# A change to a kernel

A Trainium2 kernel in Tile for eight cores. Each change is traced through the code before it is run; then its result is given, and at the end why.

## The inputs

From the reference program:

~~~python
kernel_name = 'mk_audio_tower_d1_tok_audfeat512_r4_466a31'
~~~

The reference program's inputs, by name, type and shape, before any split over the cores:

~~~text
x: bfloat16 [8, 750, 128]
L0_tok_W1: bfloat16 [128, 512]
L0_tok_b1: bfloat16 [512]
L0_tok_W2: bfloat16 [512, 512]
L0_tok_b2: bfloat16 [512]
L0_tok_W3: bfloat16 [512, 1]
L0_tok_b3: bfloat16 [1]
L0_attn_norm_w: bfloat16 [1, 1, 128]
L0_attn_w_qkv: bfloat16 [128, 1536]
L0_attn_mem_kv: bfloat16 [2, 8, 64, 8]
L0_attn_w_out: bfloat16 [512, 128]
L0_attn_b_out: bfloat16 [128]
L0_attn_out_norm_w: bfloat16 [1, 1, 128]
L0_ffn_switch_w: bfloat16 [16, 128]
L0_ffn_switch_b: bfloat16 [16]
L0_ffn_expert_w: bfloat16 [16, 128, 128]
L0_ffn_expert_b: bfloat16 [16, 128]
~~~

## The kernel

This version passes the check below.

~~~python
import numpy as np
import ml_dtypes
import concourse.bass as bass
import concourse.tile as tile
from concourse import mybir
from concourse.libnrt import PhysicalAddress, get_dma_mask_from_physical, logical_to_physical_core_id
F32 = mybir.dt.float32
BF16 = mybir.dt.bfloat16
AF = mybir.ActivationFunctionType
OP = mybir.AluOpType
AX = mybir.AxisListType
T, C, H, G, E = 750, 128, 512, 375, 16
NJ, NI, P = 6, 3, 125
CAP = 225.0
LN2 = float(np.log(2.0))
ALL = ("core_a", "core_b", "hbm")
ENG = 8
FOLD = 5
def _to_rank0(arm):
    dst = logical_to_physical_core_id(arm.logical - arm.logical % 8, arm.node_id_4, trn_type="TRN2")
    free = get_dma_mask_from_physical(arm.pa.phys, dst)
    engines = [e for e in range(16) if free >> e & 1][-ENG:]
    assert len(engines) == ENG and dst // 8 == arm.pa.phys // 8
    return PhysicalAddress.from_phys(dst), sum(1 << e for e in engines)
def input_shard_spec():
    return {"x": (ALL, None, None)}
def _consts():
    bf = ml_dtypes.bfloat16
    k = np.arange(128)
    ident = np.eye(128)
    tstrict = (k[:, None] < k[None, :]).astype(np.float64)
    tincl = (k[:, None] <= k[None, :]).astype(np.float64)
    e8t = np.stack([(2 * m + k[:, None] // 64 == np.arange(8)[None, :]) for m in range(4)], axis=1).reshape(128, 32)
    e8 = np.zeros((128, 512))
    e8[0:8] = np.arange(512)[None, :] // 64 == np.arange(8)[:, None]
    ones = np.ones((128, 128))
    rev = np.broadcast_to(np.concatenate([15.0 - np.arange(E), 3.0 - np.arange(E) // 4]), (128, 2 * E))
    tok = FOLD * (k % (P // FOLD)) + k // (P // FOLD)
    tperm = (tok[:, None] < tok[None, :]).astype(np.float64)
    cb = np.concatenate([tstrict, tincl, ones, ones / 128.0, 8.0 * e8t, e8, rev, -ident, tperm], axis=1).astype(bf)
    r = np.arange(8)
    before = (r[None, :, None] < r[:, None, None]) * np.ones((1, 1, 128))
    return cb, before.astype(np.float32).reshape(64, 128)
def kernel(tc, ins, outs):
    nc = tc.nc
    x = ins["x"]
    out = outs[0]
    cbn, befn = _consts()
    cb_d = nc.inline_tensor(cbn, name="cbf")
    bef_d = nc.inline_tensor(befn, name="cbef")
    ET = mybir.EngineType
    order = {ET.PE, ET.Activation, ET.DVE, ET.SP, ET.Pool}
    with tc.sbuf_pool(name="const", bufs=1) as cp, tc.sbuf_pool(name="work", bufs=1) as wp, tc.manual_schedule(engines=order):
        def sb(shape, dt, name):
            return wp.tile(shape, dt, name=name)
        nc.scalar.preload_act_table_set("gelu_and_others")
        xs = cp.tile([P, NJ, C], BF16, name="xs")
        xv = x[0].rearrange("(p j) c -> p j c", j=NJ)
        nc.sync.dma_start(out=xs[:, 0:3], in_=xv[:, 0:3])
        diag = sb([128, 128], F32, "diag")
        nc.gpsimd.iota(diag[:], pattern=[[-1, 128]], base=0, channel_multiplier=1, allow_small_or_imprecise_dtypes=True)
        b1r = cp.tile([4, 128], BF16, name="b1r")
        nc.gpsimd.dma_start(out=b1r[:], in_=ins["L0_tok_b1"].rearrange("(a b) -> a b", a=4))
        w1 = cp.tile([C, H], BF16, name="w1")
        nc.scalar.dma_start(out=w1[:], in_=ins["L0_tok_W1"][:])
        nc.sync.dma_start(out=xs[:, 3:6], in_=xv[:, 3:6])
        w2 = cp.tile([128, 4, H], BF16, name="w2")
        w2v = ins["L0_tok_W2"].rearrange("(k p) n -> p k n", p=128)
        nc.sync.dma_start(out=w2[:, 0:2], in_=w2v[:, 0:2])
        nc.sync.dma_start(out=w2[:, 2:4], in_=w2v[:, 2:4])
        smA = cp.tile([8, 128], BF16, name="smA")
        nc.scalar.dma_start(out=smA[0:4], in_=ins["L0_tok_b2"].rearrange("(a b) -> a b", a=4))
        nc.sync.dma_start(out=smA[4:8], in_=ins["L0_tok_W3"].rearrange("(a b) o -> a (b o)", a=4))
        warm = sb([128, 512], BF16, "warm")
        nc.vector.memset(warm[:], 0.0)
        identt = cp.tile([128, 128], BF16, name="identt")
        nc.vector.tensor_scalar(out=identt[:], in0=diag[:], scalar1=0.0, scalar2=None, op0=OP.is_equal)
        ident = identt[:]
        xsh = cp.tile([P, 1, C], BF16, name="xsh")
        nc.vector.memset(xsh[:], 0.0)
        nc.gpsimd.dma_start(out=xsh[0:P - 1], in_=x[0, NJ:].rearrange("(p j) c -> p j c", j=NJ)[:, 0:1])
        cb = cp.tile([128, cbn.shape[1]], BF16, name="cb")
        nc.sync.dma_start(out=cb[:], in_=cb_d[:])
        smB = cp.tile([17, 128], BF16, name="smB")
        nc.gpsimd.dma_start(out=smB[0:1], in_=ins["L0_attn_norm_w"][0])
        nc.gpsimd.dma_start(out=smB[1:17], in_=ins["L0_ffn_switch_w"][:])
        b3 = cp.tile([P, 1], BF16, name="b3")
        nc.gpsimd.dma_start(out=b3[:], in_=ins["L0_tok_b3"].rearrange("(a o) -> a o", a=1).broadcast_to([P, 1]))
        wqkv = cp.tile([C, 1536], BF16, name="wqkv")
        nc.sync.dma_start(out=wqkv[:], in_=ins["L0_attn_w_qkv"][:])
        mem = cp.tile([128, 2, 4, 8], BF16, name="mem")
        nc.gpsimd.dma_start(out=mem[:], in_=ins["L0_attn_mem_kv"].rearrange("t (m h) c n -> (h c) t m n", h=2))
        wout = cp.tile([128, 4, C], BF16, name="wout")
        nc.sync.dma_start(out=wout[:], in_=ins["L0_attn_w_out"].rearrange("(m p) o -> p m o", p=128))
        wob = cp.tile([128, C], BF16, name="wob")
        nc.gpsimd.dma_start(out=wob[:], in_=ins["L0_attn_out_norm_w"][0].broadcast_to([128, C]))
        bout = cp.tile([128, C], BF16, name="bout")
        sbias = cp.tile([128, E], BF16, name="sbias")
        eb = cp.tile([128, C], BF16, name="eb")
        for t in (bout, sbias, eb):
            nc.vector.memset(t[:], 0.0)
        nc.gpsimd.dma_start(out=bout[0:1], in_=ins["L0_attn_b_out"].rearrange("(a o) -> a o", a=1))
        nc.gpsimd.dma_start(out=sbias[0:1], in_=ins["L0_ffn_switch_b"].rearrange("(a o) -> a o", a=1))
        nc.gpsimd.dma_start(out=eb[0:E], in_=ins["L0_ffn_expert_b"][:])
        ew = cp.tile([128, E, C], BF16, name="ew")
        nc.sync.dma_start(out=ew[:], in_=ins["L0_ffn_expert_w"].rearrange("e f d -> f e d"))
        pid = nc.sync.partition_id()
        bef = cp.tile([128, 128], F32, name="bef")
        nc.vector.memset(bef[:], 0.0)
        nc.sync.dma_start(out=bef[0:8], in_=bef_d[bass.ds(pid * 8, 8), :])
        tstr = cb[:, 0:128]
        tinc = cb[:, 128:256]
        ones = cb[:, 256:384]
        ones128 = cb[:, 384:512]
        e8t = cb[:, 512:544].rearrange("p (m h) -> p m h", m=4)
        e8 = cb[:, 544:1056]
        rev2 = cb[0:P, 1056:1088].rearrange("p (a e) -> p a e", a=2)
        rev = cb[0:P, 1056:1072]
        nident = cb[:, 1088:1216]
        tperm = cb[:, 1216:1344]
        ngv = sb([P, G], F32, "ngv")
        nc.gpsimd.iota(ngv[:], pattern=[[-P, NI], [-1, FOLD], [-FOLD, P // FOLD]], base=0, channel_multiplier=0, allow_small_or_imprecise_dtypes=True)
        tstr_f = sb([P, P], F32, "tstr_f")
        ones375_f = sb([P, P], F32, "ones375_f")
        nc.gpsimd.memset(ones375_f[:], 1.0 / 375.0)
        nc.gpsimd.tensor_copy(out=tstr_f[:], in_=tstr[0:P, 0:P])
        hb3 = sb([P, 1], F32, "hb3")
        nc.gpsimd.tensor_scalar(out=hb3[:], in0=b3[:], scalar1=0.5, scalar2=None, op0=OP.mult)
        eps5 = sb([P, 1], F32, "eps5")
        nc.gpsimd.memset(eps5[:], 1e-5)
        two = sb([128, 1], BF16, "two")
        nc.gpsimd.memset(two[:], float(NJ * P) / G)
        six = sb([P, 1], F32, "six")
        nc.gpsimd.iota(six[:], pattern=[[0, 1]], base=0, channel_multiplier=NJ, allow_small_or_imprecise_dtypes=True)
        onej = sb([P, NJ], F32, "onej")
        nc.gpsimd.memset(onej[:], 1.0)
        xn = sb([128, 384], BF16, "xn")
        nc.gpsimd.memset(xn[:], 0.0)
        mvp = sb([128, 4, 128], BF16, "mvp")
        nc.gpsimd.memset(mvp[:], 0.0)
        nc.gpsimd.tensor_copy(out=mvp[:, :, 119:127], in_=mem[:, 1])
        bd = sb([128, 4, 128], BF16, "bd")
        nc.gpsimd.memset(bd[:], 0.0)
        nqT = sb([128, G], BF16, "nqT")
        nc.gpsimd.memset(nqT[:], 0.0)
        rqA = sb([128, G], BF16, "rqA")
        nc.gpsimd.memset(rqA[:], 0.0)
        rqB = sb([128, G], BF16, "rqB")
        nc.gpsimd.memset(rqB[:], 0.0)
        every = [sb([P // FOLD, 8, FOLD, C], BF16, "every%d" % i) for i in range(NI)]
        ekT = sb([128, 4, 384], BF16, "ekT")
        nc.gpsimd.memset(ekT[:], 0.0)
        bow = sb([128, C], BF16, "bow")
        nc.gpsimd.tensor_tensor(out=bow[:], in0=bout[:], in1=wob[:], op=OP.mult)
        call = sb([128, E], F32, "call")
        nc.gpsimd.memset(call[:], 0.0)
        ohT = sb([128, NI, 128], BF16, "ohT")
        nc.gpsimd.memset(ohT[:], 0.0)
        xT = sb([C, NJ, P], BF16, "xT")
        b1T = sb([128, 4], F32, "b1T")
        b2T = sb([128, 4], F32, "b2T")
        w3T = sb([128, 4], BF16, "w3T")
        w3f = sb([128, 4], F32, "w3f")
        swT = sb([128, 16], BF16, "swT")
        nw = sb([128, 1], F32, "nw")
        h1 = sb([128, 4, 2, G], BF16, "h1")
        h2 = sb([128, 4, 2, G], BF16, "h2")
        xneg = sb([P, C], BF16, "xneg")
        xc = sb([P, NJ + 1, C], BF16, "xc")
        xcneg = sb([P, NJ, C], BF16, "xcneg")
        ewT = sb([128, E, C], BF16, "ewT")
        ewd = sb([128, 12, C], BF16, "ewd")
        mu = sb([P, NJ], F32, "mu")
        mu7 = sb([P, 1], F32, "mu7")
        wq2 = sb([C, 1536], BF16, "wq2")
        h2v = h2[:].rearrange("h k s q -> h k (s q)")
        rsum = sb([P, 1], F32, "rsum")
        acc = sb([128, G], F32, "acc")
        accb = sb([128, G], BF16, "accb")
        th = sb([P, NJ], F32, "th")
        with tc.psum_pool(name="ps1", bufs=1, reuse_waits="tile") as pp:
            def ring(name, shape=[128, 512], dt=F32):
                return pp.tile(shape, dt, name=name, tag="p", bufs=7)
            wps = ring("wps")
            def fill(n, w=512):
                for _ in range(n):
                    nc.tensor.matmul(wps[:, 0:w], lhsT=warm[:, 0:128], rhs=warm[:, 0:w], start=True, stop=True)
            xTf = xT[:].rearrange("c j p -> c (j p)")
            def xtr(s):
                xps = ring("xps%d" % s, [C, 3, 128], BF16)
                for j in range(3):
                    nc.tensor.transpose(xps[:, j, 0:P], xs[:, 3 * s + j, :], ident[0:P, 0:P])
                nc.vector.tensor_copy(out=xT[:, 3 * s:3 * s + 3], in_=xps[:, :, 0:P])
            def small(src, n, k):
                t = pp.tile([128, 32], BF16, name="sm%d" % k, tag="sm", bufs=1)
                nc.tensor.transpose(t[:, 0:n], src[:], ident[0:n, 0:n])
                return t
            def l1(m, s):
                hp = ring("hp%d%d" % (m, s))
                nc.tensor.matmul(hp[:, 0:G], lhsT=w1[:, m * 128:(m + 1) * 128], rhs=xTf[:, s * G:(s + 1) * G], start=True, stop=True)
                nc.scalar.activation(out=h1[:, m, s], in_=hp[:, 0:G], func=AF.Gelu, bias=b1T[:, m:m + 1])
            q = {}
            def l2(m, s, ks=range(4)):
                if (m, s) not in q:
                    q[m, s] = ring("hq%d%d" % (m, s))
                for k in ks:
                    nc.tensor.matmul(q[m, s][:, 0:G], lhsT=w2[:, k, m * 128:(m + 1) * 128], rhs=h1[:, k, s], start=(k == 0), stop=(k == 3))
            def g2(m, s):
                nc.scalar.activation(out=h2[:, m, s], in_=q[m, s][:, 0:G], func=AF.Gelu, bias=b2T[:, m:m + 1])
            fill(4)
            xtr(0)
            t = small(b1r, 4, 0)
            nc.vector.tensor_copy(out=b1T[:], in_=t[:, 0:4])
            l1(0, 0)
            l1(1, 0)
            xtr(1)
            l1(2, 0)
            l1(3, 0)
            l1(0, 1)
            l2(0, 0, (0, 1))
            l1(1, 1)
            l2(1, 0, (0, 1))
            l1(2, 1)
            l1(3, 1)
            t = small(smA, 8, 1)
            nc.vector.tensor_copy(out=b2T[:], in_=t[:, 0:4])
            nc.vector.tensor_copy(out=w3f[:], in_=t[:, 4:8])
            nc.vector.tensor_copy(out=w3T[:], in_=t[:, 4:8])
            nc.vector.tensor_reduce(out=mu[:], in_=xs[:], axis=AX.X, op=OP.add)
            nc.vector.tensor_scalar(out=mu[:], in0=mu[:], scalar1=1.0 / C, scalar2=None, op0=OP.mult)
            l2(0, 0, (2, 3))
            g2(0, 0)
            l2(1, 0, (2, 3))
            g2(1, 0)
            l2(2, 0)
            g2(2, 0)
            l2(3, 0)
            g2(3, 0)
            l2(0, 1)
            g2(0, 1)
            nc.vector.tensor_scalar(out=acc[:], in0=h2[:, 0, 0], scalar1=w3f[:, 0:1], scalar2=None, op0=OP.mult)
            for k in (1, 2, 3):
                nc.vector.scalar_tensor_tensor(out=accb[:] if k == 3 else acc[:], in0=h2[:, k, 0], scalar=w3f[:, k:k + 1], in1=acc[:], op0=OP.mult, op1=OP.add)
            for j in range(NJ):
                nc.vector.tensor_scalar(out=xc[:, j], in0=xs[:, j], scalar1=mu[:, j:j + 1], scalar2=None, op0=OP.subtract)
            nc.vector.tensor_reduce(out=mu7[:], in_=xsh[:], axis=AX.X, op=OP.add)
            nc.vector.tensor_scalar(out=mu7[:], in0=mu7[:], scalar1=1.0 / C, scalar2=None, op0=OP.mult)
            nc.vector.tensor_scalar(out=xc[:, NJ], in0=xsh[:, 0], scalar1=mu7[:], scalar2=None, op0=OP.subtract)
            nc.vector.tensor_scalar(out=xcneg[:], in0=xc[:, 1:], scalar1=-1.0, scalar2=None, op0=OP.mult)
            nc.vector.tensor_scalar(out=xneg[:], in0=xsh[:, 0], scalar1=-1.0, scalar2=None, op0=OP.mult)
            for m in (1, 2, 3):
                l2(m, 1)
                g2(m, 1)
            lp = ring("lp")
            for j in range(3):
                nc.tensor.matmul(lp[0:P, j:j + 1], lhsT=accb[:, j * P:(j + 1) * P], rhs=ones[:, 0:1], start=(j == 0), stop=True, skip_group_check=True)
            for k in range(4):
                for j in range(3, NJ):
                    nc.tensor.matmul(lp[0:P, j:j + 1], lhsT=h2v[:, k, j * P:(j + 1) * P], rhs=w3T[:, k:k + 1], start=False, stop=(k == 3), skip_group_check=True)
            nc.scalar.activation(out=th[:], in_=lp[0:P, 0:NJ], func=AF.Tanh, bias=hb3[:], scale=0.5, accum_out=rsum[:])
        pfx = sb([P, NJ], F32, "pfx")
        cs = sb([P, NJ], F32, "cs")
        rt = sb([P, 1], F32, "rt")
        fb = sb([P, NJ, G], BF16, "fb")
        fd = sb([P, NJ, G], BF16, "fd")
        hn = sb([P, NI, C], F32, "hn")
        sq = sb([128, G], BF16, "sq")
        rs = sb([128, G], F32, "rs")
        lnv = sb([128, G], F32, "lnv")
        negk = sb([128, 4], F32, "negk")
        negq = sb([P, NI, 8], BF16, "negq")
        ek = sb([128, 4, 3, 128], BF16, "ek")
        vb = sb([128, 3, 512], BF16, "vb")
        eq = sb([128, 4, G], BF16, "eq")
        qn = sb([128, 4, G], BF16, "qn")
        rqn = sb([P, NI, 8], BF16, "rqn")
        mm = sb([128, 4, C], BF16, "mm")
        mmw = sb([128, 4, C], BF16, "mmw")
        ksum = sb([128, 4], F32, "ksum")
        rk = sb([128, 4], F32, "rk")
        with tc.psum_pool(name="ps2", bufs=1, reuse_waits="tile") as pp:
            def bank(b, shape, dt=F32, name="t"):
                return pp.tile(shape, dt, name=name, tag="b%d" % b)
            def fill2(b, n):
                ft = bank(b, [128, 512], name="ft")
                for _ in range(n):
                    nc.tensor.matmul(ft[:], lhsT=warm[:, 0:128], rhs=warm[:], start=True, stop=True)
            tot = bank(2, [P, 2], name="tot")
            op_ = bank(4, [P, 2], name="op_")
            hps = bank(3, [128, 512], name="hps")
            nc.tensor.matmul(tot[:, 0:1], lhsT=ones128[:, 0:P], rhs=two[:], start=True, stop=False)
            fill2(0, 2)
            for t, w in ((op_, tstr_f), (tot, ones375_f)):
                nc.tensor.matmul(t[:, 0:1], lhsT=w[:], rhs=rsum[:], start=(t is op_), stop=True)
            nc.vector.tensor_tensor_scan(out=pfx[:], data0=onej[:], data1=th[:], initial=six[:], op0=OP.add, op1=OP.add)
            fill2(5, 5)
            nc.vector.reciprocal(out=rt[:], in_=tot[:, 0:1])
            nc.vector.tensor_scalar(out=cs[:], in0=pfx[:], scalar1=op_[:, 0:1], scalar2=rt[:], op0=OP.add, op1=OP.mult)
            ffs = {}
            for j in (0, 2, 4):
                ffs[j] = sb([P, G], BF16, "ff%d" % j)
                nc.scalar.activation(out=ffs[j][:], in_=ngv[:], func=AF.Relu, bias=cs[:, j:j + 1])
            nc.scalar.preload_act_table_set("natural_log_exp_and_others")
            for j in (5, 1, 3):
                ffs[j] = sb([P, G], BF16, "ff%d" % j)
            def ff(j):
                nc.vector.tensor_scalar(out=ffs[j][:], in0=ngv[:], scalar1=cs[:, j:j + 1], scalar2=1.0, op0=OP.add, op1=OP.min)
            def clamp(j):
                if j % 2:
                    nc.vector.tensor_scalar(out=fb[:, j], in0=ffs[j][:], scalar1=0.0, scalar2=None, op0=OP.max)
                else:
                    nc.vector.tensor_scalar(out=fb[:, j], in0=ffs[j][:], scalar1=1.0, scalar2=None, op0=OP.min)
            def step(j, eng=nc.vector):
                eng.tensor_tensor(out=fd[:, j], in0=fb[:, j], in1=fb[:, j - 1], op=OP.subtract)
            def warp(w, f, st=False, sp=False):
                nc.tensor.matmul(hps[:, 0:G], lhsT=w, rhs=f, start=st, stop=sp)
            smb = bank(7, [128, 32], BF16, name="smb")
            ff(1)
            ff(3)
            clamp(1)
            warp(xcneg[:, 1], fb[:, 1], st=True)
            clamp(0)
            step(1, nc.gpsimd)
            warp(xc[:, 0], fb[:, 0])
            nc.tensor.transpose(smb[:, 0:17], smB[:], ident[0:17, 0:17])
            clamp(3)
            warp(xcneg[:, 3], fb[:, 3])
            clamp(2)
            warp(xc[:, 2], fb[:, 2])
            step(2, nc.gpsimd)
            nc.gpsimd.tensor_tensor(out=ewd[:].rearrange("f (g l) d -> f g (l d)", l=4), in0=ew[:, 0:12].rearrange("f (g l) d -> f g (l d)", l=4),
                                    in1=ew[:, 12:16].rearrange("f l d -> f (l d)").unsqueeze(1).broadcast_to([128, 3, 4 * C]), op=OP.subtract)
            ff(5)
            clamp(4)
            warp(xc[:, 4], fb[:, 4])
            warp(xc[:, 1], fd[:, 1])
            clamp(5)
            warp(xcneg[:, 5], fb[:, 5])
            step(3)
            warp(xc[:, 3], fd[:, 3])
            step(5)
            warp(xc[:, 5], fd[:, 5], sp=True)
            nc.vector.tensor_copy(out=nw[:], in_=smb[:, 0:1])
            nc.vector.tensor_copy(out=swT[:], in_=smb[:, 1:17])
            step(4)
            hnp = bank(5, [P, 512], name="hnp")
            vps = [bank((4, 6, 7)[i], [128, 128], name="vps%d" % i) for i in range(NI)]
            nc.vector.tensor_scalar(out=wq2[:], in0=wqkv[:], scalar1=nw[:], scalar2=None, op0=OP.mult)
            nats = []
            vt2 = bank(2, [128, 512], name="vt2")
            for m in range(4):
                nc.tensor.matmul(vt2[:, m * 128:(m + 1) * 128], lhsT=mvp[:, m], rhs=ident, start=(m == 0), stop=False, skip_group_check=True)
            for f, j, r in ((fb, 0, xs[:, 0]), (fb, 5, xneg[:]), (fd, 1, xs[:, 1]), (fd, 3, xs[:, 3]), (fd, 5, xs[:, 5]), (fd, 4, xs[:, 4]), (fd, 2, xs[:, 2])):
                for i in range(NI):
                    nats.append((hnp[:, i * 128:(i + 1) * 128], f[:, j, i * P:(i + 1) * P], r))
            def nat(n):
                for _ in range(n):
                    st, sp = len(nats) == 21, len(nats) <= 3
                    o, l, r = nats.pop(0)
                    nc.tensor.matmul(o, lhsT=l, rhs=r, start=st, stop=sp, skip_group_check=True)
            def ln_sq(i):
                c = slice(i * P, (i + 1) * P)
                nc.scalar.activation(out=sq[:, c], in_=hps[:, c], func=AF.Square)
                nc.tensor.matmul(vps[i][:, 0:P], lhsT=ones128, rhs=sq[:, c], start=True, stop=True)
            def ln_ln(i):
                c = slice(i * P, (i + 1) * P)
                nc.scalar.activation(out=lnv[:, c], in_=vps[i][:, 0:P], func=AF.Ln, scale=float(2.0 ** 40))
            def ln_rs(i):
                c = slice(i * P, (i + 1) * P)
                nc.scalar.activation(out=rs[:, c], in_=lnv[:, c], func=AF.Exp, scale=-0.5, bias=20.0 * LN2)
                nc.vector.scalar_tensor_tensor(out=xn[:, c], in0=rs[:, c], scalar=float(np.sqrt(128e29)), in1=hps[:, c], op0=OP.min, op1=OP.mult)
            qts = []
            def qnat(i):
                qt = bank((0, 1, 4)[i], [P, 512], name="qt%d" % i)
                nc.tensor.matmul(qt[:], lhsT=xn[:, i * P:(i + 1) * P], rhs=wq2[:, 0:512], start=True, stop=True)
                qts.append(qt)
            def qmax(i):
                nc.vector.tensor_reduce(out=negq[:, i], in_=qts[i][:].rearrange("p (h d) -> p h d", h=8), axis=AX.X, op=OP.max, negate=True)
            vts = [bank((7, 6)[t], [128, 512], name="vt%d" % t) for t in (0, 1)] + [vt2]
            def vnat(t):
                nc.tensor.matmul(vts[t][:], lhsT=xn[:, t * 128:(t + 1) * 128], rhs=wq2[:, 1024:1536], start=(t < 2), stop=True, skip_group_check=True)
            def vcopy(t):
                nc.scalar.copy(out=vb[:, t], in_=vts[t][:])
            nat(4)
            ln_sq(0)
            nat(2)
            ln_sq(1)
            nat(2)
            ln_sq(2)
            nat(13)
            ln_ln(0)
            ln_ln(1)
            ln_rs(0)
            ln_ln(2)
            ln_rs(1)
            ln_rs(2)
            qnat(0)
            vnat(0)
            vcopy(0)
            qnat(1)
            vnat(1)
            vcopy(1)
            qnat(2)
            vnat(2)
            vcopy(2)
            nc.scalar.copy(out=hn[:].rearrange("p i c -> p (i c)"), in_=hnp[:, 0:384])
            for i in range(NI):
                qmax(i)
            KB = (5, 2, 6, 3)
            kts = {}
            def kmat(m):
                kt = bank(KB[m], [128, 512], name="kt%d" % m)
                nc.tensor.matmul(kt[:, 0:G], lhsT=wq2[:, 512 + m * 128:512 + (m + 1) * 128], rhs=xn[:, 0:G], start=True, stop=True)
                nc.tensor.matmul(kt[:, G:G + 8], lhsT=ident, rhs=mem[:, 0, m], start=True, stop=True)
                kts[m] = kt
            qTs = {}
            def qmat(m):
                qT = bank((1, 4, 0, 7)[m], [128, 512], name="qT%d" % m)
                qTs[m] = qT
                nc.tensor.matmul(qT[:, 0:G], lhsT=wq2[:, m * 128:(m + 1) * 128], rhs=xn[:, 0:G], start=True, stop=True)
            nqp = bank(1, [8, NI, 128], BF16, name="nqp")
            def qsub(m):
                nc.tensor.matmul(qTs[m][:, 0:G], lhsT=e8[:, m * 128:(m + 1) * 128], rhs=nqT[:], start=False, stop=True, skip_group_check=True)
            def nqt(i):
                nc.tensor.transpose(nqp[:, i, 0:P], negq[:, i], ident[0:P, 0:P])
            nqTv = nqT[0:8].rearrange("h (i p) -> h i p", i=NI)
            kmat(3)
            nqt(0)
            nqt(1)
            qmat(3)
            kmat(2)
            nqt(2)
            nc.scalar.copy(out=nqTv[:], in_=nqp[:, :, 0:P])
            qmat(2)
            kmat(1)
            kmat(0)
            qsub(3)
            qsub(2)
            qmat(1)
            qsub(1)
            def kmax(m):
                nc.vector.tensor_reduce(out=negk[:, m:m + 1], in_=kts[m][:, 0:G + 8], axis=AX.X, op=OP.max, negate=True)
            def kexp(m):
                nc.scalar.activation(out=ekT[:, m, 0:G + 8], in_=kts[m][:, 0:G + 8], func=AF.Exp, bias=negk[:, m:m + 1], accum_out=ksum[:, m:m + 1])
            tps = {}
            def ktr(m):
                tps[m] = bank(KB[m], [128, 3, 128], BF16, name="ktp%d" % m)
                for t in range(3):
                    nc.tensor.transpose(tps[m][:, t], ekT[:, m, t * 128:(t + 1) * 128], ident)
            def kev(m):
                nc.vector.tensor_copy(out=ek[:, m], in_=tps[m][:])
            kmax(3)
            kmax(2)
            kmax(1)
            kmax(0)
            def qexp(m):
                nc.scalar.activation(out=eq[:, m], in_=qTs[m][:, 0:G], func=AF.Exp)
            kexp(3)
            qexp(3)
            qexp(2)
            qexp(1)
            rqs = (rqB, rqA)
            sns = [None, None]
            def qsum(m):
                a = m // 2
                if m % 2:
                    sns[a] = bank((1, 0)[a], [P, NI, 4], name="sn%d" % a)
                for i in range(NI):
                    nc.tensor.matmul(sns[a][:, i], lhsT=eq[:, m, i * P:(i + 1) * P], rhs=e8t[:, m, 4 * a:4 * a + 4],
                                     start=(m % 2 == 1 and i == 0), stop=(m % 2 == 0), skip_group_check=True)
            def qrec(a):
                with nc.allow_low_precision("softmax weights are bf16"):
                    nc.vector.reciprocal(out=rqn[:, :, 4 * a:4 * a + 4], in_=sns[a][:])
            def qrt(a):
                rqp = bank((1, 0)[a], [4, NI, 128], BF16, name="rqp%d" % a)
                for i in range(NI):
                    nc.tensor.transpose(rqp[:, i, 0:P], rqn[:, i, 4 * a:4 * a + 4], ident[0:P, 0:P])
                nc.vector.tensor_copy(out=rqs[a][0:4].rearrange("h (i p) -> h i p", i=NI), in_=rqp[:, :, 0:P])
            rbs = {}
            def rbm(m):
                rb = bank({3: 7, 2: 3, 1: 4, 0: 0}[m], [128, 512], name="rb%d" % m)
                rbs[m] = rb
                nc.tensor.matmul(rb[:, 0:G], lhsT=e8[:, (m % 2) * 128:(m % 2 + 1) * 128], rhs=rqs[m // 2][:], start=True, stop=True)
            def qnm(m):
                nc.vector.tensor_tensor(out=qn[:, m], in0=rbs[m][:, 0:G], in1=eq[:, m], op=OP.mult)
            qmat(0)
            qsub(0)
            qexp(0)
            kexp(2)
            kexp(1)
            kexp(0)
            qsum(3)
            qsum(2)
            qrec(1)
            ktr(3)
            kev(3)
            fill2(7, 1)
            qrt(1)
            qsum(1)
            qsum(0)
            qrec(0)
            ktr(2)
            kev(2)
            rbm(3)
            qnm(3)
            ktr(1)
            nc.scalar.copy(out=ek[:, 1], in_=tps[1][:])
            qrt(0)
            ktr(0)
            nc.scalar.copy(out=ek[:, 0], in_=tps[0][:])
            rbm(2)
            qnm(2)
            nc.vector.reciprocal(out=rk[:], in_=ksum[:])
            cts = [None, bank(6, [128, 2, 128], name="ct1")]
            mps = [bank(2, [128, 2, C], name="mp0"), None]
            def ctx(d):
                for m in (2 * d + 1, 2 * d):
                    for t in range(3):
                        nc.tensor.matmul(cts[d][:, m % 2], lhsT=vb[:, t, m * 128:(m + 1) * 128], rhs=ek[:, m, t], start=(t == 0), stop=(t == 2))
            ctx(1)
            rbm(1)
            qnm(1)
            cts[0] = bank(7, [128, 2, 128], name="ct0")
            ctx(0)
            rbm(0)
            qnm(0)
            mps[1] = bank(3, [128, 2, C], name="mp1")
            for d in (1, 0):
                nc.scalar.copy(out=bd[0:64, 2 * d:2 * d + 2, 0:64], in_=cts[d][0:64, :, 0:64])
                nc.scalar.copy(out=bd[64:128, 2 * d:2 * d + 2, 64:128], in_=cts[d][64:128, :, 64:128])
            for m in (3, 2, 1, 0):
                nc.tensor.matmul(mps[m // 2][:, m % 2], lhsT=bd[:, m], rhs=wout[:, m], start=True, stop=True)
            for m in (3, 2):
                nc.scalar.activation(out=mm[:, m], in_=mps[1][:, m % 2], func=AF.Copy, scale=rk[:, m:m + 1])
            nc.vector.tensor_tensor(out=mm[:, 0:2], in0=mps[0][:], in1=rk[:, 0:2].unsqueeze(2).broadcast_to([128, 2, C]), op=OP.mult)
            nc.vector.tensor_tensor(out=mmw[:], in0=mm[:], in1=wob[:].unsqueeze(1).broadcast_to([128, 4, C]), op=OP.mult)
            aos = [bank((4, 1, 0)[i], [P, C], name="ao%d" % i) for i in range(NI)]
            aws = [bank((5, 6, 3)[i], [P, C], name="aw%d" % i) for i in range(NI)]
            def attn(outs_, bias, w, tiles):
                for i in tiles:
                    nc.tensor.matmul(outs_[i][:], lhsT=ones[:, 0:P], rhs=bias[:], start=True, stop=False)
                for m in (3, 2, 1, 0):
                    for i in tiles:
                        nc.tensor.matmul(outs_[i][:], lhsT=qn[:, m, i * P:(i + 1) * P], rhs=w[:, m], start=False, stop=(m == 0))
            attn(aos, bout, mm, range(NI))
            def etr(b, e0, n):
                t = bank(b, [128, n, C], BF16, name="etp%d" % e0)
                for q_ in range(n):
                    nc.tensor.transpose(t[:, q_], (ewd if e0 < 12 else ew)[:, e0 + q_], ident)
                return t
            et0 = etr(7, 12, 4)
            attn(aws, bow, mmw, [0])
            attn(aws, bow, mmw, [1, 2])
            et1 = etr(2, 0, 8)
            ss = sb([P, NI], F32, "ss")
            rs2 = sb([P, NI], F32, "rs2")
            sqs = sb([P, NI, C], BF16, "sqs")
            hr = sb([P, NI, C], F32, "hr")
            ao2 = sb([P, C], F32, "ao2")
            xf = sb([P, NI, C], BF16, "xf")
            xfT = sb([128, G], BF16, "xfT")
            st6 = sb([P, NI, 6], F32, "st6")
            mv2 = sb([P, NI, 2], F32, "mv2")
            rstd = sb([P, NI], F32, "rstd")
            xp = []
            for i in range(2):
                nc.scalar.activation(out=sqs[:, i], in_=aos[i][:], func=AF.Square, accum_out=ss[:, i:i + 1])
            nc.vector.tensor_copy(out=ao2[:], in_=aos[2][:])
            nc.vector.scalar_tensor_tensor(out=sqs[:, 2], in0=ao2[:], scalar=1.0, in1=ao2[:], op0=OP.mult, op1=OP.mult, accum_out=ss[:, 2:3])
            nc.vector.tensor_copy(out=ewT[:, 12:16], in_=et0[:])
            et2 = etr(7, 8, 4)
            def rms(i, n):
                nc.scalar.activation(out=rs2[:, i:i + n], in_=ss[:, i:i + n], func=AF.Ln, scale=float(2.0 ** 40))
                nc.scalar.activation(out=rs2[:, i:i + n], in_=rs2[:, i:i + n], func=AF.Exp, scale=-0.5, bias=20.0 * LN2)
                nc.vector.tensor_scalar(out=rs2[:, i:i + n], in0=rs2[:, i:i + n], scalar1=1e12, scalar2=float(np.sqrt(128.0)), op0=OP.min, op1=OP.mult)
            rms(0, 1)
            def res(i):
                nc.vector.scalar_tensor_tensor(out=hr[:, i], in0=aws[i][:], scalar=rs2[:, i:i + 1], in1=hn[:, i], op0=OP.mult, op1=OP.add)
            def stat(i):
                nc.vector.bn_stats(out=st6[:, i], in_=hr[:, i])
            def aggr(i):
                nc.vector.bn_aggr(out=mv2[:, i], in_=st6[:, i])
            def rst(i, n):
                nc.scalar.activation(out=rstd[:, i:i + n], in_=mv2[:, i:i + n, 1], func=AF.Ln, bias=eps5[:])
                nc.scalar.activation(out=rstd[:, i:i + n], in_=rstd[:, i:i + n], func=AF.Exp, scale=-0.5)
            xp += [bank((2, 4, 1)[i], [128, 128], BF16, name="xp%d" % i) for i in range(NI)]
            lg = [bank(0, [P, 1, E], name="lg0"), bank(5, [P, 2, E], name="lg1")]
            for n, t in enumerate(lg):
                nc.tensor.matmul(t[:], lhsT=ones[:, 0:P], rhs=sbias[:].unsqueeze(1).broadcast_to([128, n + 1, E]), start=True, stop=False, skip_group_check=True)
            fill2(6, 5)
            res(0)
            rms(1, 2)
            stat(0)
            nc.scalar.copy(out=ewT[:, 0:4], in_=et1[:, 0:4])
            res(1)
            aggr(0)
            rst(0, 1)
            nc.scalar.copy(out=ewT[:, 4:8], in_=et1[:, 4:8])
            res(2)
            stat(1)
            stat(2)
            aggr(1)
            aggr(2)
            rst(1, 2)
            def norm(i):
                nc.vector.tensor_scalar(out=xf[:, i], in0=hr[:, i], scalar1=mv2[:, i, 0:1], scalar2=rstd[:, i:i + 1], op0=OP.subtract, op1=OP.mult)
            def xtrans(i):
                nc.tensor.transpose(xp[i][:, 0:P], xf[:, i], ident[0:P, 0:P])
                nc.scalar.copy(out=xfT[:, i * P:(i + 1) * P], in_=xp[i][:, 0:P])
            norm(0)
            xtrans(0)
            nc.scalar.copy(out=ewT[:, 8:12], in_=et2[:])
            norm(1)
            norm(2)
            def logits(i):
                nc.tensor.matmul(lg[i > 0][:, max(i - 1, 0)], lhsT=xfT[:, i * P:(i + 1) * P], rhs=swT[:], start=False, stop=True, skip_group_check=True)
            dd = [bank(b, [P, (C, C, C + NI * E)[i]], name="dd%d" % i) for i, b in enumerate((6, 3, 4))]
            def minus(i):
                nc.tensor.matmul(dd[i][:, 0:C], lhsT=nident[0:P, 0:P], rhs=xf[:, i], start=True, stop=False, skip_group_check=(i == 2))
            mx = sb([P, NI], F32, "mx")
            pr = sb([P, NI], F32, "pr")
            nmx = sb([P, NI], F32, "nmx")
            le = sb([P, NI, E], F32, "le")
            rr = sb([P, NI, 2, E], BF16, "rr")
            rg = sb([P, NI, 2], BF16, "rg")
            oh = sb([P, NI, E], BF16, "oh")
            om = sb([P, NI, 4], F32, "om")
            rev3 = rev.unsqueeze(1).broadcast_to([P, NI, E])
            cnt = sb([1, E], F32, "cnt")
            xm = sb([128, 3, G], BF16, "xm")
            ys = {}
            yp = sb([P, NI, 4, C], BF16, "yp")
            def lgi(i):
                return lg[i > 0][:, max(i - 1, 0)]
            def rank_(i):
                nc.vector.scalar_tensor_tensor(out=rr[:, i], in0=lgi(i).unsqueeze(1).broadcast_to([P, 2, E]), scalar=mx[:, i:i + 1], in1=rev2, op0=OP.is_ge, op1=OP.mult)
            def group(i):
                nc.tensor.matmul(rbp[i > 0][:, i * P:(i + 1) * P], lhsT=rg[:, i, 1:2].broadcast_to([P, 128]), rhs=ident[0:P, 0:P], start=True, stop=True)
            def mask(g, i, n=1):
                c = slice(i * P, (i + n) * P)
                nc.vector.scalar_tensor_tensor(out=xm[:, g, c], in0=rbp[i > 0][:, c], scalar=float(3 - g), in1=xfT[:, c], op0=OP.is_equal, op1=OP.mult)
            ysb = {(0, 0): 7, (1, 0): 2, (2, 0): 1, (2, 2): 0}
            def expert(i, l0=0, l1_=4, gs=(3, 0, 1, 2)):
                if (i, l0, l1_) not in ys:
                    y = bank(ysb[i, l0], [P, l1_ - l0, C], name="ys%d%d" % (i, l0))[:]
                    for l in range(l0, l1_):
                        ys[i, l] = y[:, l - l0]
                    if l1_ - l0 == 4:
                        ys[i, 2, 4] = y[:, 2:4]
                    ys[i, l0, l1_] = y
                c = slice(i * P, (i + 1) * P)
                for g in gs:
                    nc.tensor.matmul(ys[i, l0, l1_].rearrange("p l c -> p (l c)"), lhsT=xm[:, g, c] if g < 3 else xfT[:, c],
                                     rhs=ewT[:, 4 * g + l0:4 * g + l1_].rearrange("d e f -> d (e f)"), start=(g == 3), stop=(g == 2))
            base = sb([P, NI, C], F32, "base")
            pw = sb([P, NI, E], F32, "pw")
            psel = sb([P, NI], F32, "psel")
            ka = sb([P, NI], F32, "ka")
            ob = [sb([P, C], BF16, "ob%d" % i) for i in range(NI)]
            def dprod(i, l0, l1_):
                nc.vector.tensor_tensor(out=yp[:, i, l0:l1_], in0=ys[i, l0, l1_], in1=om[:, i, l0:l1_].unsqueeze(2).broadcast_to([P, l1_ - l0, C]), op=OP.mult)
            def aprod(i, l0, l1_):
                for l in range(l0, l1_):
                    nc.scalar.activation(out=yp[:, i, l], in_=ys[i, l], func=AF.Copy, scale=om[:, i, l:l + 1])
            def total(i):
                for l in range(4):
                    nc.tensor.matmul(dd[i][:, 0:C], lhsT=ident[0:P, 0:P], rhs=yp[:, i, l], start=False, stop=(l == 3), skip_group_check=(i == 2))
            def final(i):
                nc.vector.scalar_tensor_tensor(out=ob[i][:], in0=dd[i][:, 0:C], scalar=ka[:, i:i + 1], in1=base[:, i], op0=OP.mult, op1=OP.add)
            logits(0)
            xtrans(1)
            xtrans(2)
            nc.vector.tensor_reduce(out=mx[:, 0:1], in_=lg[0][:], axis=AX.X, op=OP.max)
            minus(0)
            minus(1)
            logits(1)
            logits(2)
            expert(0, gs=(3,))
            minus(2)
            rank_(0)
            nc.scalar.activation(out=nmx[:, 0:1], in_=mx[:, 0:1], func=AF.Copy, scale=-1.0)
            def gate(i):
                nc.scalar.activation(out=le[:, i], in_=lgi(i), func=AF.Exp, bias=nmx[:, i:i + 1], accum_out=pr[:, i:i + 1])
            gate(0)
            nc.vector.tensor_reduce(out=rg[:, 0], in_=rr[:, 0], axis=AX.X, op=OP.max)
            nc.vector.tensor_reduce(out=mx[:, 1:], in_=lg[1][:], axis=AX.X, op=OP.max)
            rank_(1)
            rank_(2)
            nc.scalar.activation(out=nmx[:, 1:], in_=mx[:, 1:], func=AF.Copy, scale=-1.0)
            gate(1)
            gate(2)
            rbp = [bank(1, [128, 512], name="rbp0"), bank(0, [128, 512], name="rbp1")]
            group(0)
            expert(1, gs=(3,))
            nc.vector.tensor_reduce(out=rg[:, 1:], in_=rr[:, 1:], axis=AX.X, op=OP.max)
            mask(0, 0)
            mask(1, 0)
            group(1)
            group(2)
            nc.vector.tensor_tensor(out=oh[:], in0=rev3, in1=rg[:, :, 0:1].broadcast_to([P, NI, E]), op=OP.is_equal)
            expert(0, gs=(0,))
            mask(2, 0)
            cps = bank(5, [1, E], name="cps")
            for i in range(NI):
                nc.tensor.matmul(cps[:], lhsT=ones[0:P, 0:1], rhs=oh[:, i], start=(i == 0), stop=(i == NI - 1))
            nc.scalar.copy(out=cnt[:], in_=cps[:])
            with tc.collective(replica_groups=[list(range(8))], shared_outs=[call[0:8]], sems=1) as cc:
                (recv,) = cc.sems
                inc = cc.remote_dma_broadcast_einops(call[0:8], cnt[:], remote_sem=recv, repeat="R p f -> S (R p) f")
                cc.wait_inc(recv, inc, acquire=[call[0:8]])
            expert(0, gs=(1, 2))
            mask(0, 1, 2)
            nc.vector.tensor_reduce(out=om[:], in_=oh[:].rearrange("p i (g l) -> p i l g", l=4), axis=AX.X, op=OP.add)
            mask(1, 1, 2)
            mask(2, 1, 2)
            nc.vector.reciprocal(out=pr[:], in_=pr[:])
            nc.gpsimd.tensor_tensor(out=base[:, 2], in0=xf[:, 2], in1=pr[:, 2:3].broadcast_to([P, C]), op=OP.mult)
            nc.gpsimd.tensor_add(out=base[:, 2], in0=base[:, 2], in1=hr[:, 2])
            for i in range(2):
                nc.vector.scalar_tensor_tensor(out=base[:, i], in0=xf[:, i], scalar=pr[:, i:i + 1], in1=hr[:, i], op0=OP.mult, op1=OP.add)
            expert(2, 0, 2, gs=(3,))
            expert(1, gs=(0, 1, 2))
            aprod(0, 0, 4)
            otp = bank(5, [E, NI, 128], BF16, name="otp")
            for i in range(NI):
                nc.tensor.transpose(otp[:, i, 0:P], oh[:, i], ident[0:P, 0:P])
            dprod(1, 2, 4)
            nc.vector.tensor_copy(out=ohT[0:E, :, 0:P], in_=otp[:, :, 0:P])
            pos = dd[2][:, C:].rearrange("p (i e) -> p i e", i=NI)
            nc.tensor.matmul(pos[:], lhsT=tperm[0:P, 0:P], rhs=oh[:], start=False, stop=False, skip_group_check=True)
            nc.tensor.matmul(pos[:, 1:3], lhsT=ones[0:P, 0:P], rhs=oh[:, 0:1].broadcast_to([P, 2, E]), start=False, stop=False, skip_group_check=True)
            nc.tensor.matmul(pos[:, 2:3], lhsT=ones[0:P, 0:P], rhs=oh[:, 1:2], start=False, stop=False, skip_group_check=True)
            nc.tensor.matmul(pos[:], lhsT=bef[:, 0:P], rhs=call[:].unsqueeze(1).broadcast_to([128, NI, E]), start=False, stop=True, skip_group_check=True)
            nc.vector.tensor_tensor(out=pw[:], in0=pos[:], in1=oh[:], op=OP.mult)
            nc.vector.tensor_reduce(out=psel[:], in_=pw[:], axis=AX.X, op=OP.add)
            nc.vector.scalar_tensor_tensor(out=ka[:], in0=psel[:], scalar=CAP + 0.5, in1=pr[:], op0=OP.is_lt, op1=OP.mult)
            def ebias(i):
                nc.tensor.matmul(dd[i][:, 0:C], lhsT=ohT[:, i, 0:P], rhs=eb[:], start=False, stop=False, skip_group_check=(i == 2))
            expert(2, 0, 2, gs=(0, 1, 2))
            ebias(0)
            total(0)
            expert(2, 2, 4)
            ebias(1)
            aprod(1, 0, 2)
            total(1)
            ebias(2)
            aprod(2, 0, 2)
            final(0)
            dprod(2, 2, 4)
            final(1)
            total(2)
            final(2)
            with tc.collective(replica_groups=[list(range(8))], shared_outs=[e[:] for e in every], sems=NI) as cc:
                for arm in tc.SwitchCoreId([ET.Pool, ET.SP]):
                    rank = arm.logical % 8
                    if not rank:
                        cc.wait_entry_barrier(synchronizes=[e[:] for e in every])
                    for i, recv in enumerate(cc.sems):
                        if rank:
                            dst, mask_ = _to_rank0(arm)
                            pieces = [([ob[i][f * (P // FOLD):(f + 1) * (P // FOLD)]], [bass.Dst(every[i][:, rank, f], rid=dst.rid, pnc=dst.pnc, write_sem=recv.sem)]) for f in range(FOLD)]
                            cc.remote_dma_fused([bass.RemoteDMATransfer(dma_engine_mask=mask_, pieces=pieces, alu_op=bass.HOSTGEN_ALU_COPY)])
                        else:
                            nc.gpsimd.dma_start(out=out[0, i * P:(i + 1) * P].rearrange("(q f) c -> f q c", f=FOLD), in_=ob[i][:])
                            cc.wait_inc(recv, 7 * ENG, acquire=[every[i][:]])
                            nc.sync.dma_start(out=out[1:8, i * P:(i + 1) * P].rearrange("r (q f) c -> q r (f c)", f=FOLD), in_=every[i][:, 1:8].rearrange("q r f c -> q r (f c)"))
~~~

## The check

Each version is built for the chip and then run in the instruction-level simulator with its race detector on. The run must end, and the outputs must be finite and agree with the reference within bounds. A version can fail by a data race, a semaphore race, a deadlock, NaN or inf, wrong values, a read of memory that it has not written, or a refusal by the build. The simulator fills memory that was never written with NaN and refuses most reads of bytes that still belong to an earlier tile. Tile gives a tile its slot at its first write; tiles of one tag take their slots in the order in which the code first writes them, while other ready work may be reordered; a deadlock over slots is found when the kernel is built.

## Change 1, to the kernel above

~~~diff
--- before.py
+++ after.py
@@ -625,6 +625,7 @@
             rg = sb([P, NI, 2], BF16, "rg")
             oh = sb([P, NI, E], BF16, "oh")
             om = sb([P, NI, 4], F32, "om")
+            om8 = sb([P, NI, 8], F32, "om8")
             rev3 = rev.unsqueeze(1).broadcast_to([P, NI, E])
             cnt = sb([1, E], F32, "cnt")
             xm = sb([128, 3, G], BF16, "xm")
@@ -675,30 +676,34 @@
             minus(1)
             logits(1)
             logits(2)
-            expert(0, gs=(3,))
-            minus(2)
             rank_(0)
             nc.scalar.activation(out=nmx[:, 0:1], in_=mx[:, 0:1], func=AF.Copy, scale=-1.0)
             def gate(i):
                 nc.scalar.activation(out=le[:, i], in_=lgi(i), func=AF.Exp, bias=nmx[:, i:i + 1], accum_out=pr[:, i:i + 1])
             gate(0)
             nc.vector.tensor_reduce(out=rg[:, 0], in_=rr[:, 0], axis=AX.X, op=OP.max)
+            rbp = [bank(1, [128, 512], name="rbp0")]
+            group(0)
+            expert(0, gs=(3,))
+            minus(2)
             nc.vector.tensor_reduce(out=mx[:, 1:], in_=lg[1][:], axis=AX.X, op=OP.max)
+            mask(0, 0)
             rank_(1)
             rank_(2)
             nc.scalar.activation(out=nmx[:, 1:], in_=mx[:, 1:], func=AF.Copy, scale=-1.0)
             gate(1)
             gate(2)
-            rbp = [bank(1, [128, 512], name="rbp0"), bank(0, [128, 512], name="rbp1")]
-            group(0)
             expert(1, gs=(3,))
+            expert(0, gs=(0,))
             nc.vector.tensor_reduce(out=rg[:, 1:], in_=rr[:, 1:], axis=AX.X, op=OP.max)
-            mask(0, 0)
             mask(1, 0)
+            rbp.append(bank(0, [128, 512], name="rbp1"))
             group(1)
             group(2)
-            nc.vector.tensor_tensor(out=oh[:], in0=rev3, in1=rg[:, :, 0:1].broadcast_to([P, NI, E]), op=OP.is_equal)
-            expert(0, gs=(0,))
+            nc.gpsimd.tensor_tensor(out=oh[:], in0=rev3, in1=rg[:, :, 0:1].broadcast_to([P, NI, E]), op=OP.is_equal)
+            nc.gpsimd.tensor_add(out=om8[:], in0=oh[:, :, 0:8], in1=oh[:, :, 8:16])
+            nc.gpsimd.tensor_add(out=om[:], in0=om8[:, :, 0:4], in1=om8[:, :, 4:8])
+            expert(0, gs=(1,))
             mask(2, 0)
             cps = bank(5, [1, E], name="cps")
             for i in range(NI):
@@ -708,9 +713,8 @@
                 (recv,) = cc.sems
                 inc = cc.remote_dma_broadcast_einops(call[0:8], cnt[:], remote_sem=recv, repeat="R p f -> S (R p) f")
                 cc.wait_inc(recv, inc, acquire=[call[0:8]])
-            expert(0, gs=(1, 2))
+            expert(0, gs=(2,))
             mask(0, 1, 2)
-            nc.vector.tensor_reduce(out=om[:], in_=oh[:].rearrange("p i (g l) -> p i l g", l=4), axis=AX.X, op=OP.add)
             mask(1, 1, 2)
             mask(2, 1, 2)
             nc.vector.reciprocal(out=pr[:], in_=pr[:])
~~~

### Trace

1. The diff, hunk by hunk:
   - New SBUF tile `om8`, [P, 3, 8] F32.
   - `expert(0, gs=(3,))` (bank 7) and `minus(2)` (bank 4) move behind `group(0)`.
   - `rbp0` (bank 1) and `group(0)` move ahead of the second `mx` reduction; `mask(0, 0)` moves ahead of `rank_(1)`.
   - `expert(0, gs=(0,))` moves ahead of the `rg[:, 1:]` reduction.
   - `rbp1` (bank 0) is appended just before `group(1)`.
   - `oh` moves from Vector to GpSimd; two GpSimd adds build `om`, and the Vector `om` reduction goes.
   - `expert(0, gs=(1, 2))` is split around the count and the collective.

2. List indexing. `group(0)` uses `rbp[i > 0]`, index 0, present in the one-element list. `mask(0, 0)` and `mask(1, 0)` also use index 0. Index 1 is first used by `group(1)`, directly after `rbp.append(...)`. No index is out of range.

3. Does `group(0)` have its input and its bank? It reads `rg[:, 0, 1:2]`, written by the Vector reduction of `rr[:, 0]` just above it. Bank 1 held `xp[2]`; its last reader is the ScalarE copy in `xtrans(2)`, earlier in the code. Neither needs anything behind `group(0)`, so the slot is freed.

4. Can the new orders form a cycle?
   - PE: `logits(1)`, `logits(2)`, `group(0)`, `expert(0, gs=(3,))`, `minus(2)`, `expert(1, gs=(3,))`, `expert(0, gs=(0,))`, `group(1)`.
   - Vector: `rank_(0)`, `rg[:, 0]`, `mx[:, 1:]`, `mask(0, 0)`, `rank_(1)`, `rank_(2)`, `rg[:, 1:]`, `mask(1, 0)`.
   - `group(0)` waits for `rg[:, 0]`, which needs only `logits(0)`. `mask(0, 0)` waits for `group(0)`. `expert(0, gs=(0,))` waits for `mask(0, 0)`. `group(1)` waits for `rg[:, 1:]`, whose logits are already on PE.
   - ScalarE's gates need `mx` and logits only.
   Every edge points forward; no cycle.

5. Bank 0: can `rbp1` overwrite `lg0` early? Readers of `lg0` are the `mx[:, 0:1]` reduction, `rank_(0)` and `gate(0)`, all written before `group(1)`. Tile's release waits for all of them. Later, `ys` (2, 2) takes bank 0 after `mask(2, 1, 2)`, the last reader of `rbp1`. Closed.

6. Banks 7, 4 and 2. Bank 7 held `et2`, last read by the copy into `ewT[:, 8:12]`; bank 4 held `xp[1]`, last read in `xtrans(1)`; bank 2 held `xp[0]`. All those copies precede. Bank 1 goes to `ys` (2, 0) only after `mask(2, 0)`.

7. Is each masked operand ready for `expert(0)`? `mask(g, i)` takes the group first. `gs=(0,)` follows `mask(0, 0)`; `gs=(1,)` follows `mask(1, 0)`; `gs=(2,)` follows `mask(2, 0)`. Tile-0 columns 0:125 are covered in each. Accumulation stays 3, 0, 1, 2, with start at 3 and stop at 2. Between them `expert(1, gs=(3,))` starts in bank 2, and the Trainium skill's PSUM page confines a first matmul's clearing to its own bank, so bank 7's sum survives.

8. `minus(2)` and `pos`. `minus(2)` still starts bank 4 before any other write to `dd[2]`; columns C: have clear bits, so the first `pos` matmul overwrites. Unchanged by the later position.

9. Are the GpSimd operands legal? `rev3` comes from `cb`, `rg`, `oh`, `om8` and `om` are all SBUF tiles, so the skill's ban on GpSimd in PSUM is not touched. Shapes are [P, 3, 16], [P, 3, 8], [P, 3, 4]. The skill does not list which comparisons GpSimd accepts; `is_equal` on small bf16 integers is an ordinary elementwise operation, and that is a residual doubt only.

10. Is `om` the same value? `om8[j] = oh[j] + oh[j+8]`, and `om[l] = om8[l] + om8[l+4]`, giving oh at l, l+4, l+8, l+12. The old rearrangement `(g l) -> l g` summed those same four. Values are 0 or 1 in F32, exact.

11. Cross-core hazard on GpSimd: the skill warns that consecutive Pool instructions are no barrier between Q7 cores. Each add reads the partitions its own core wrote, P rows from partition 0, and Tile adds semaphores for dependencies regardless. Closed.

12. Readers of `oh` and `om` behind the two adds: the `cps` matmuls, `otp` transposes, `pos` matmuls, `pw`, `aprod` and `dprod` come later in the code and get Tile waits. On Pool all three instructions precede the collective and the `base[:, 2]` work, so the count cannot wait on its own collective. `rg[:, 1:]` is written before `oh` reads it. `om8` adds 96 bytes per partition before padding; growth is small.

13. No fault was found. The riskiest new access is the GpSimd write of `oh` feeding `cps`; it closes because its inputs are complete at the `rg[:, 1:]` reduction and it stands before the collective. The remaining risk is a builder rule on the GpSimd comparison. The forecast is a pass.

Verdict before the run: it passes the check (chance of passing: 86 in 100).

### Result

The version was refused by the build.

~~~text
AssertionError: tensor_tensor on nc.gpsimd: is_equal with in0 dt.bfloat16, in1 dt.bfloat16 and out dt.bfloat16 has no Pool-engine datapath: with a floating-point out the Pool engine runs only pow, or add, subtract and mult on floating-point inputs (neuron-cc: NCC_IBIR766 "the Pool engine only supports pow/add/subtract/mult for float TensorTensor", or NCC_IXCG966 / NCC_IXCG083 when in0 is a 32- or 64-bit integer); use nc.vector.tensor_tensor
~~~

## Trying a fix

Steps 9 and 13 left the GpSimd comparison as a residual doubt; the message settles it. The `is_equal` writing `oh`, with bf16 inputs and output, has no Pool datapath, which in a `tensor_tensor` with a floating-point out runs only pow, add, subtract and mult. That line returns to Vector; both GpSimd adds building `om8` and `om` may stay.

~~~diff
--- before.py
+++ after.py
@@ -701,5 +701,5 @@
             group(1)
             group(2)
-            nc.gpsimd.tensor_tensor(out=oh[:], in0=rev3, in1=rg[:, :, 0:1].broadcast_to([P, NI, E]), op=OP.is_equal)
+            nc.vector.tensor_tensor(out=oh[:], in0=rev3, in1=rg[:, :, 0:1].broadcast_to([P, NI, E]), op=OP.is_equal)
             nc.gpsimd.tensor_add(out=om8[:], in0=oh[:, :, 0:8], in1=oh[:, :, 8:16])
             nc.gpsimd.tensor_add(out=om[:], in0=om8[:, :, 0:4], in1=om8[:, :, 4:8])
~~~

The comparison runs on Vector again, as in the passing kernel, behind `rg[:, 1:]` and ahead of `mask(2, 0)`. The two adds use floating-point inputs and outputs, and `add` is among the operations that the message allows. What remains is whether the bf16 inputs with F32 output of `om8` are accepted, and whether the moved banks hide a second fault. Existing Pool lines already mix bf16 and F32, so the first of these risks weighs little. Chance of passing: 88 in 100.

The patched version passed the check.

The run confirms that the comparison alone was refused: with it on Vector the version builds and passes in the simulator; it was not run on a chip. The patch cures the fault for the check. It gives up the part of the change that took `oh` off Vector, and keeps the two adds on Pool and the new order. The moved lines passed together, none tested alone.

## Why change 1 failed

The deciding rule stands in the build's message: what a `tensor_tensor` on the Pool engine can run depends on the operation and the dtypes, and with a floating-point out it has no comparison. `rev3` is a view of `cb`, and `cb`, `rg` and `oh` are all declared BF16, so the line falls under that rule.

Before the change, `oh` was computed by `nc.vector.tensor_tensor`, so the Pool limit never applied to it.

On a chip. The build refuses this version, so no program exists and nothing reaches a chip.

The trace in hindsight. Step 9 went wrong. It raised the right question, then closed it with "`is_equal` on small bf16 integers is an ordinary elementwise operation, and that is a residual doubt only". Ordinary on Vector was taken as available on GpSimd. In the printed kernel every comparison (`identt`, `rank_`, `mask`, `oh`, `ka`) runs on `nc.vector`, while its GpSimd `tensor_tensor` calls use only `OP.mult` and `OP.subtract`, so nothing there supported the move. Those lines show the lack of a precedent; the operation list is taken from the message. Step 13 named the builder rule as the remaining risk, yet forecast a pass.

Step 11 is narrower than it sounds but holds: `oh`, `om8` and `om` all start at partition 0, so each core reads its own rows. Step 3 holds: `group(0)` waits for the ScalarE copy of `xp[2]` in `xtrans(2)`, which frees bank 1, and that copy needs nothing behind `group(0)`. The order arguments of steps 4 to 8 fit the patched version, which keeps that order and passed.

To carry over. When a change moves a `tensor_tensor` from Vector to GpSimd, check its operation and dtypes against what Pool runs: with a floating-point out, pow, or add, subtract and mult on floating-point inputs, so a comparison such as `is_equal` with a bf16 out is refused.
